# A change to a kernel

A Trainium2 kernel in raw Bass. Each change is traced through the code before it is run; then its result is given, and at the end why.

## The inputs

The reference program's inputs, by name, type and shape:

~~~text
x: float32 [32, 32, 512]
ctx_1024: float32 [32, 257, 512]
mask_BxS2_bf0: bool [32, 257]
L0_xattn_Wq: float32 [512, 1024]
L0_xattn_bq: float32 [1024]
L0_xattn_Wk: float32 [512, 1024]
L0_xattn_bk: float32 [1024]
L0_xattn_Wv: float32 [512, 1024]
L0_xattn_bv: float32 [1024]
L0_xattn_Wo: float32 [1024, 512]
L0_xattn_bo: float32 [512]
L0_attn_w_qkv: float32 [3072, 512]
L0_attn_w_gate: float32 [1024, 512]
L0_attn_w_out: float32 [512, 1024]
L0_ffn_gate_w: float32 [64, 512]
L0_ffn_w_gate: float32 [64, 384, 512]
L0_ffn_w_up: float32 [64, 384, 512]
L0_ffn_w_down: float32 [64, 512, 384]
L1_xattn_Wq: float32 [1024, 512]
L1_xattn_bq: float32 [1024]
L1_xattn_Wk: float32 [1024, 512]
L1_xattn_bk: float32 [1024]
L1_xattn_Wv: float32 [1024, 512]
L1_xattn_bv: float32 [1024]
L1_xattn_Wo: float32 [512, 1024]
L1_xattn_bo: float32 [512]
L1_attn_Wq: float32 [512, 512]
L1_attn_Wk: float32 [512, 512]
L1_attn_Wv: float32 [512, 512]
L1_attn_Wo: float32 [512, 512]
L1_ffn_W_experts: float32 [8, 512, 512]
L1_ffn_b_experts: float32 [8, 512]
L1_ffn_W_router: float32 [8, 512]
L1_ffn_b_router: float32 [8]
~~~

## The kernel

This version passes the check below. Parts that the changes do not touch are left out, as marked.

~~~python
import itertools
from contextlib import ExitStack, contextmanager
import concourse.bass as bass
from concourse import mybir
F32 = mybir.dt.float32
BF16 = mybir.dt.bfloat16
I32 = mybir.dt.int32
U32 = mybir.dt.uint32
U8 = mybir.dt.uint8
ALU = mybir.AluOpType
ACT = mybir.ActivationFunctionType
AX = mybir.AxisListType
P = 128
B, S, D = 32, 32, 512
TILES = B * S // P
SEQS = P // S
KD = D // P
NCTX = 257
TAIL = NCTX - S
H = 16
DH = 64
HD = H * DH
BANK = 512
EXPERTS, TOPK, CAP, INTER = 64, 8, 128, 384
EXPERTS1, TOPK1 = 8, 2
SLOTS = 4
ROUND = 8
TAILS = 6
EW = KD * INTER * 2 + INTER // P * D
MASKED = -1e30
EPS = 1e-5
INFO = 6
NOWHERE = 4096
UNSEEN = 1024
SPARSE = TILES - 1
PLACES = B * S
BLOCKS1 = SPARSE * P * TOPK1 // P + EXPERTS1 - 1
SPARE = (EXPERTS1 - 1) * P
# ... lines 39 to 44 stand in the diff
    def __init__(self):
        self.n, self.i, self.per = 0, None, 0
    def add(self, k=1):
        self.n += k
    def value(self, back=0):
        n = self.n - back
        return n if self.i is None else self.i * self.per + n
@contextmanager
def rounds(eng, n, per):
    starts = [c.n for c, _ in per]
    with eng.Fori(0, n) as i:
        for c, k in per:
            c.i, c.per = i, k
        yield i
    for (c, k), start in zip(per, starts):
        assert c.n == start + k, (c.n - start, k)
        c.i, c.per, c.n = None, 0, start + k * n
def wait(eng, sem, value):
    if not isinstance(value, int) or value > 0:
        eng.wait_ge(sem, value)
class Counts:
    def __init__(self):
        self.xn, self.proj, self.tp, self.p, self.sm = Count(), Count(), Count(), Count(), Count()
        self.s, self.o, self.ctxh = Count(), Count(), Count()
        self.e, self.gate, self.pt, self.sel, self.route = Count(), Count(), Count(), Count(), Count()
        self.vals, self.xn2, self.sel1, self.xr = Count(), Count(), Count(), Count()
        self.tail = [Count(), Count()]
        self.ctxT, self.ctxr = [Count(), Count()], [Count(), Count()]
class Attention:
    def __init__(self, name, dh, loads, cross=False, gated=False, rope=False):
        self.name, self.dh, self.loads = name, dh, loads
        self.cross, self.gated, self.rope = cross, gated, rope
        self.width = H * dh
        self.halves = self.width // BANK
        self.chunks = self.width // P
        self.parts = 1 if rope else 2
# ... lines 81 to 89 left out
def build(nc, t):
    with ExitStack() as ctx:
        def sb(name, words, dt=F32):
            return ctx.enter_context(nc.sbuf_tensor(name, [P, words], dt))[:, :]
        def sem(name):
            return ctx.enter_context(nc.semaphore(name))
        def carve(buf, base, *sizes):
            for n in sizes:
                assert base + n <= buf.shape[1], (base, n)
                yield buf[:, base:base + n]
                base += n
        x = sb("x", TILES * D)
        arena = sb("arena", 33280)
        work = sb("work", 14464)
        small = sb("small", 1240)
        ident = sb("ident", P)
        psum = ctx.enter_context(nc.psum_tensor("psum", [P, 8 * BANK], F32))[:, :]
        bank = [psum[:, n * BANK:(n + 1) * BANK] for n in range(8)]
        PROJ, SCORE, TP = 0, 2, 6
        W = KD * HD
        wq0, wk0, wv0, wo0 = carve(arena, 0, W, W, W, W)
        wgate0, wout0 = carve(arena, 0, W, W)
        wqkv0, bq0, bk0, bv0, bo0, bv0_group = carve(arena, 17408, 3 * W, HD // P, HD // P, HD, D, HD // 4)
        slots = list(carve(arena, 2 * W, *[EW] * SLOTS))
        wk1, wv1, qp, ut = carve(arena, 0, W, W, KD * H * P, KD * H * P)
        wo1, wq1, bo1 = carve(arena, 24576, W, W, D)
        W1 = KD * D
        awv1, rope, xn2 = carve(arena, 0, W1, 4 * D, TILES * D)
        awo1, awq1, awk1 = carve(arena, 26624, W1, W1, W1)
        (wexp1,) = carve(arena, 2 * W, EXPERTS1 * W1)
        xn, xnT = carve(work, 0, D, D)
        (ctxh, qT, kT, v, gT, oT, s, pT, tail0, tail1) = carve(
            work, 2 * D, D, HD, HD, HD, HD, HD, H * S, H * S, KD * TAIL, KD * TAIL)
        tail = [tail0, tail1]
        q, k = tail0[:, 0:D], tail1[:, 0:D]
        (vrw,) = carve(work, 9216, TILES * D)
        csum, vrest, vrestT, vrw_part = carve(work, 13312, KD * B, HD // 4, 2 * P, P)
        router0, tokens, tri, ones = carve(arena, 32768, KD * EXPERTS, TILES * 3, P // 2, P // 2)
# ... lines 128 to 133 stand in the diff
            arena, 29696, EXPERTS, EXPERTS, EXPERTS, TOPK, EXPERTS, EXPERTS, EXPERTS // 2, EXPERTS // 2, D, D, D)
        selb, cumb, slotinfo, tri, ones = (b.bitcast(BF16) for b in (selb, cumb, slotinfo, tri, ones))
        onehot, xg, xgT = [onehot0.bitcast(BF16), onehot1.bitcast(BF16)], [xg0, xg1], [xgT0, xgT1]
        hid, y = [hid0, hid1], [y0, y1]
        (q1, qT1, qk, p1, pT1, ctxT0, ctxr0, ctxT1, ctxr1, plast0, plast1, ctx_last, bq1, bk1, bv1) = carve(
            work, 2 * D, HD, HD, HD, SEQS * NCTX, 2 * SEQS * P, *[KD * NCTX, 2 * D] * 2, H * S, H * S, KD * B, HD, HD, HD // P)
        ctxT, ctxr, plast = [ctxT0, ctxT1], [ctxr0, ctxr1], [plast0, plast1]
        oT1 = qT1
        (alibi,) = carve(work, 2 * D, H * S)
        (xn2T, router1, brouter, iota8, ebase, blockno, blockrow, tri1, ones1, bexp, eqk) = carve(
            arena, 24576, D, KD * EXPERTS1, EXPERTS1, EXPERTS1, EXPERTS1, BLOCKS1 * EXPERTS1, BLOCKS1, P // 2, P // 2, D,
            TILES * TOPK1 * EXPERTS1)
        (xgk0, xgk1, xgk2, xgk3, xgkT0, xgkT1, yk0, yk1, yk2, wmat) = carve(
            work, 9480, D, D, D, D, D, D, D, D, D, TILES * S)
        (share,) = carve(arena, 0, TILES * TOPK1 * EXPERTS1)
        xgk, xgkT, yk, wT = [xgk0, xgk1, xgk2, xgk3], [xgkT0, xgkT1], [yk0, yk1, yk2], xn[:, 0:TILES * S]
        yg = list(carve(arena, 0, *[D] * (SPARSE * TOPK1)))
        (zeros,) = carve(work, 13900, D)
        tri1, ones1 = tri1.bitcast(BF16), ones1.bitcast(BF16)
        def some(n, at=[0]):
            at[0] += n
            assert at[0] <= 1240, at
            return small[:, at[0] - n:at[0]]
        stats, mv, var, half, root, step = some(6), some(2), some(1), some(1), some(1), some(1)
        mean1, root1 = some(TILES), some(TILES)
        negmax, total, inv, restp = some(H), some(H), some(H), some(H)
        blockmask, causal, rshare = some(S), some(S), some(TILES)
        keymask = some(TILES * S)
        keymask_u8 = some(TILES * S // 4)
        top, rsum, rinv = some(1), some(1), some(1)
        gidx, sidx, wslot = carve(keymask_u8, 2 * H, ROUND, ROUND, ROUND)
        fidx, empty, zero, held = some(1), some(1), some(1), some(1)
        ctok, crow, negc = some(H), some(H), some(SEQS)
        sums = restp[:, 0:SEQS]
        w12, slots1 = some(TILES * TOPK1), some(TILES * TOPK1)
# ... lines 169 to 171 left out
        both1, place_all, ystart = some(TOPK1 * EXPERTS1), some(TILES * TOPK1), some(EXPERTS1)
        yslots1 = some(TILES * TOPK1).bitcast(U32)
        pair1 = some(TOPK1)
        filled, upto0, upto1 = some(EXPERTS1), some(2 * EXPERTS1), some(2 * EXPERTS1)
        passed, blocke, blocks_ = wmat[:, 0:BLOCKS1 * EXPERTS1], some(BLOCKS1), some(BLOCKS1)
        wfrom, rowfrom = some(BLOCKS1).bitcast(I32), some(BLOCKS1).bitcast(I32)
        xn_d = nc.dram_tensor("xn_rows", (B * S, D), F32, kind="Internal").ap()
        x_d = nc.dram_tensor("x_rows", (B * S, D), F32, kind="Internal").ap()
        xs_d = nc.dram_tensor("expert_rows", (ROWS1, D), F32, kind="Internal").ap()
        y_d = nc.dram_tensor("expert_results", (BLOCKS1 * P, D), F32, kind="Internal").ap()
        vrw_d = nc.dram_tensor("rest_rows", (B, D), F32, kind="Internal").ap()
        s_x0, s_x = sem("x_tile0_loaded"), sem("x_loaded")
        s_ident, s_const = sem("identity_loaded"), sem("constants_loaded")
        s_w = {n: sem("loaded_" + n) for n in ("q0", "k0", "v0", "o0", "bias_qk0", "bias_vo0", "qkv0", "gate0", "out0", "tables0", "iota128",
                                         "k1", "v1", "q1", "o1", "ctx_last", "bias_q1", "bias1", "bo1", "rope", "alibi", "aq1", "ak1", "av1", "ao1",
                                         "tables1", "experts1")}
        s_ctxh, s_tail_used = sem("ctx_head_loaded"), sem("ctx_tail_summed")
        s_tail = [sem("ctx_tail_even_loaded"), sem("ctx_tail_odd_loaded")]
        s_vrw_d, s_vrw = sem("rest_rows_written"), sem("rest_rows_loaded")
        s_ready = sem("small_tables_ready")
        s_xn = sem("xn_ready")
        s_proj, s_proj_free = sem("projection_full"), sem("projection_taken")
        s_tp, s_tp_free = sem("transposed_full"), sem("transposed_taken")
        s_s, s_sm, s_p = sem("scores_full"), sem("scores_masked"), sem("probs_ready")
        s_gate = sem("gate_ready")
        s_e, s_pt = sem("exponentials_ready"), sem("probs_turned")
        s_o, s_o_ready = sem("output_full"), sem("output_ready")
        s_end = {n: sem("finished_" + n) for n in ("xattn0", "attn0", "moe0", "xattn1", "attn1")}
        s_out = sem("stored")
        s_xn_d, s_x_d, s_x_back = sem("xn_rows_written"), sem("x_rows_written"), [sem("x_tile0_back"), sem("x_back")]
        s_logit, s_exp, s_sel = sem("logits_ready"), sem("routing_exp_ready"), sem("choice_ready")
        s_ew = [sem(f"expert_weights_{j}") for j in range(SLOTS)]
        s_onehot, s_idx, s_slot = sem("onehot_ready"), sem("slots_full"), sem("slots_ready")
        s_gather = [sem("gathered_even"), sem("gathered_odd")]
        s_xgt, s_xgt_free = sem("slots_turned"), sem("slots_turned_taken")
# ... lines 207 to 212 stand in the diff
        s_wmat, s_final = sem("expert_shares_ready"), sem("tile_final")
        s_xr = sem("routed_rows_normalised")
        s_xn2, s_sel1, s_place1 = sem("rows_normalised"), sem("choice1_ready"), sem("places_ready")
        s_zeros, s_cleared, s_scat1 = sem("zeros_ready"), sem("expert_rows_cleared"), sem("expert_rows_scattered")
        s_table, s_whole, s_yplace = sem("block_table_ready"), sem("last_tile_final"), sem("result_places_ready")
        s_xg1 = [sem(f"block_rows_{j}") for j in range(AHEAD)]
        s_y1 = [sem(f"block_results_stored_{j}") for j in range(3)]
        s_bias, s_bias_taken = sem("bias_full"), sem("bias_taken")
        s_yg = [sem(f"results_gathered_{j}") for j in range(SPARSE)]
        xattn0 = Attention("xattn0", DH, {"q": "q0", "k": "k0", "v": "v0", "out": "o0"}, cross=True)
        attn0 = Attention("attn0", DH, {"q": "qkv0", "gate": "gate0", "out": "out0"}, gated=True)
        attn1 = Attention("attn1", D // H, {"q": "aq1", "k": "ak1", "v": "av1", "out": "ao1"}, rope=True)
        weights = {(attn1, "q"): awq1, (attn1, "k"): awk1, (attn1, "v"): awv1, (attn1, "out"): awo1, (xattn0, "q"): wq0, (xattn0, "k"): wk0, (xattn0, "v"): wv0,
                   (xattn0, "out"): wo0, (attn0, "gate"): wgate0, (attn0, "out"): wout0}
        for n, which in enumerate("qkv"):
            weights[attn0, which] = wqkv0[:, n * W:(n + 1) * W]
        block = ctx.enter_context(nc.Block())
        CROSS_PROJ = 3 + H // 2
        CROSS_TILE = CROSS_PROJ + SEQS * KD + 3
        CROSS_TP = 3 * SEQS + 2 + H // 2
        def pe_project(pe, c, emit, banks=2):
            wait(pe, s_proj_free, c.proj.value(banks - 1))
            emit(bank[PROJ + c.proj.n % banks]).then_inc(s_proj, 1)
            c.proj.add()
        def pe_project_act(pe, c, emit):
            wait(pe, s_tp_free, c.tp.value(1))
            emit(bank[TP + c.tp.n % 2]).then_inc(s_tp, 1)
            c.tp.add()
        def pe_transpose(pe, c, pieces):
            wait(pe, s_tp_free, c.tp.value(1))
            to = bank[TP + c.tp.n % 2]
            for j, src in enumerate(pieces):
                done = nc.tensor.transpose(to[:, j * P:(j + 1) * P], src, ident[:, :])
            done.then_inc(s_tp, 1)
            c.tp.add()
# ... lines 248 to 264 left out
        def router_logits(pe, c, turned):
            wait(pe, s_tp_free, turned)
            def emit(to):
                for j in range(KD):
                    done = nc.tensor.matmul(to[:, 0:EXPERTS], xrT[:, j * P:(j + 1) * P],
                                            router0[:, j * EXPERTS:(j + 1) * EXPERTS], start=(j == 0), stop=(j == KD - 1))
                return done
            pe_project(pe, c, emit)
        def slot_positions(pe, c):
            c.sel.add()
            wait(pe, s_sel, c.sel.value())
            def emit(to):
                nc.tensor.matmul(to[:, 0:EXPERTS], tri, selb, start=True, stop=False)
                return nc.tensor.matmul(to[:, 0:EXPERTS], ones, cumb, start=False, stop=True)
# ... lines 279 to 300 left out
        def attention_pe(pe, st, c, following=None, entered=False):
# ... lines 302 to 339 left out
            def scores(turned):
# ... lines 341 to 343 left out
                for ch in range(st.chunks):
                    for b in range(SEQS):
                        own = slice(ch * P + b * S, ch * P + (b + 1) * S)
                        for r in range(st.rows):
                            rows = slice(r * st.dh, (r + 1) * st.dh)
                            done = nc.tensor.matmul(bank[SCORE + r][b * S:(b + 1) * S, ch * S:(ch + 1) * S],
# ... lines 350 to 357 left out
            def values():
# ... lines 359 to 361 left out
                for ch in range(st.chunks):
                    for b in range(SEQS):
                        own = slice(b * S, (b + 1) * S)
                        for r in range(st.rows):
                            h, n = ch * st.rows + r, r * st.chunks + ch
                            done = nc.tensor.matmul(bank[SCORE + b][r * st.dh:(r + 1) * st.dh, ch * S:(ch + 1) * S],
# ... lines 368 to 504 left out
        def experts_pe(pe, c):
            def slots_of(e, r):
                wait(pe, s_onehot, ROUND * r + e + 1)
                wait(pe, s_slot, ROUND * r + e)
                info = slotinfo.rearrange("p (t e n) -> p t e n", t=TILES, e=EXPERTS)
                for j in range(TILES):
# ... lines 511 to 513 left out
                    else:
                        rhs = slotinfo[:, bass.ds(at * INFO + j * EXPERTS * INFO, INFO)]
                    done = nc.tensor.matmul(bank[7][:, 0:INFO], onehot[e % 2][:, j * CAP:(j + 1) * CAP], rhs,
                                            start=(j == 0), stop=(j == TILES - 1))
                done.then_inc(s_idx, 1)
            def turn(e, r):
                wait(pe, s_gather[e % 2], 64 * r + 16 * (e // 2) + 16)
                wait(pe, s_xgt_free, ROUND * r + e)
                for j in range(KD):
                    done = nc.tensor.transpose(bank[4][:, j * P:(j + 1) * P], xg[e % 2][:, j * P:(j + 1) * P], ident)
                done.then_inc(s_xgt, 1)
            def gate_up(e, r):
                wait(pe, s_ew[e % SLOTS], 32 * r + 16 * (e // SLOTS) + 16)
                wait(pe, s_xgt_free, ROUND * r + e + 1)
                for m in range(2):
                    w = slots[e % SLOTS][:, m * KD * INTER:(m + 1) * KD * INTER]
                    to = bank[e % 2 * 2 + m]
                    for n in range(INTER // P):
                        for j in range(KD):
                            at = j * INTER + n * P
                            done = nc.tensor.matmul(to[:, n * P:(n + 1) * P], w[:, at:at + P],
                                                    xgT[e % 2][:, j * P:(j + 1) * P], start=(j == 0), stop=(j == KD - 1))
                    done.then_inc([s_g, s_gu][m], 1)
            def down(e, r):
                wait(pe, s_h, ROUND * r + e + 1)
                w = slots[e % SLOTS][:, 2 * KD * INTER:]
                for j in range(INTER // P):
                    done = nc.tensor.matmul(bank[5 + e % 2], hid[e % 2][:, j * P:(j + 1) * P], w[:, j * D:(j + 1) * D],
                                            start=(j == 0), stop=(j == INTER // P - 1))
                done.then_inc(s_y, 1)
            for e in range(3):
                slots_of(e, 0)
            turn(0, 0)
            gate_up(0, 0)
            slots_of(3, 0)
            turn(1, 0)
            def eight(r, final):
                for e in range(ROUND):
                    if not (final and e >= ROUND - 1):
                        gate_up(e + 1, r)
                    if not (final and e >= ROUND - 2):
                        turn(e + 2, r)
                    if not (final and e >= ROUND - 4):
                        slots_of(e + 4, r)
                    down(e, r)
# ... lines 559 to 564 stand in the diff
            def project_q(behind):
                wait(pe, s_proj_free, c.proj.value(behind))
                w = wq1.rearrange("p (k n) -> p k n", k=KD)
                for half_ in range(2):
                    def emit(to):
                        for j in range(KD):
                            done = nc.tensor.matmul(to, xnT[:, j * P:(j + 1) * P], w[:, j, half_ * BANK:(half_ + 1) * BANK],
                                                    start=(j == 0), stop=(j == KD - 1))
                        return done
                    pe_project(pe, c, emit)
            def turn_q():
                for half_ in range(2):
                    wait(pe, s_proj_free, c.proj.value(1 - half_))
                    pe_transpose(pe, c, [q1[:, (half_ * 4 + j) * P:(half_ * 4 + j + 1) * P] for j in range(4)])
            def queries_wk():
                turned = c.tp.value(1), c.tp.value()
                for pair in range(H // 2):
                    if pair % 4 == 0:
                        wait(pe, s_tp_free, turned[pair // 4])
                    wait(pe, s_proj_free, c.proj.value(1))
                    wait(pe, s_tp_free, c.tp.value(1))
                    for j in range(KD):
                        at = pair * D + j * P
                        for off, to in ((0, bank[PROJ + c.proj.n % 2]), (DH, bank[TP + c.tp.n % 2])):
                            done = nc.tensor.matmul(to[:, j * P:(j + 1) * P], wk1[off:off + DH, at:at + P],
                                                    qT1[off:off + DH, pair * P:(pair + 1) * P], start=True, stop=True)
                            if j == KD - 1:
                                done.then_inc(s_tp if off else s_proj, 1)
                    c.proj.add()
                    c.tp.add()
            def scores(b, rows=range(4)):
                if rows[0] == 0:
                    c.ctxT[b % 2].add(16)
                    wait(pe, s_ctxT[b % 2], c.ctxT[b % 2].value())
                for rt in rows:
                    for j in range(KD):
                        done = nc.tensor.matmul(bank[SCORE + rt][:, 0:NCTX], qpv[:, j, b, rt * P:(rt + 1) * P],
# ... lines 602 to 623 left out
            def mix_last(turned):
# ... lines 625 to 632 left out
                pair = [bank[PROJ + (c.proj.n + j) % 2] for j in range(2)]
# ... lines 634 to 668 left out
            def tile(final):
# ... lines 670 to 674 left out
                turn_weights(lambda: None if final else pe_turn_xn(pe, c, 1))
                mix_last((c.tp.value(1), c.tp.value()))
                mixed = c.proj.value()
                if not final:
# ... lines 679 to 683 left out
                if not final:
# ... lines 685 to 703 left out
        def moe1_pe(pe, c, turned):
# ... lines 705 to 725 left out
            def biases(group):
                pe.wait_ge(s_bias_taken, 4 * group)
                for r in range(4):
                    own = slice(r * S, (r + 1) * S)
                    nc.tensor.matmul(bank[SCORE + r], wT[own, group * P:(group + 1) * P], bexp[own, :],
# ... lines 731 to 792 left out
        def dve_take(dve, c, op, banks=2):
            c.proj.add()
            wait(dve, s_proj, c.proj.value())
            op(bank[PROJ + (c.proj.n - 1) % banks]).then_inc(s_proj_free, 1)
# ... lines 797 to 804 left out
        def take_router_logits(dve, c):
            dve_take(dve, c, lambda src: nc.vector.tensor_copy(logit, src[:, 0:EXPERTS]))
            dve.drain()
            nc.vector.tensor_reduce(top, logit, AX.X, ALU.max, negate=True).then_inc(s_logit, 1)
        def choose_slots(dve, c):
# ... lines 810 to 819 left out
            nc.vector.tensor_single_scalar(selb, marked, 0.0, ALU.is_lt).then_inc(s_sel, 1)
            nc.vector.tensor_single_scalar(sel, marked, 0.0, ALU.is_lt)
# ... lines 822 to 825 left out
        def note_slots(dve, c, i):
            nc.vector.scalar_tensor_tensor(wsel, prob, rinv, sel, ALU.mult, ALU.mult)
            info = slotinfo[:, bass.ds(i * EXPERTS * INFO, EXPERTS * INFO)].rearrange("p (e n) -> p e n", n=INFO)
            place = tokens[:, bass.ds(i * 3, 3)]
            nc.vector.tensor_copy(info[:, :, 0:3], place.unsqueeze(1).broadcast_to([P, EXPERTS, 3]))
# ... lines 831 to 836 left out
            nc.vector.tensor_scalar(sel, sel, -float(UNSEEN), float(UNSEEN), ALU.mult, ALU.add)
            dve.drain()
            dve_take(dve, c, lambda src: nc.vector.tensor_tensor(posm[:, bass.ds(i * EXPERTS, EXPERTS)], src[:, 0:EXPERTS],
# ... lines 840 to 847 left out
        def choose_experts(dve, c, i):
# ... lines 849 to 862 left out
            nc.vector.tensor_tensor(own.rearrange("p (r e) -> p r e", r=TOPK1), iota8.unsqueeze(1).broadcast_to([P, TOPK1, EXPERTS1]),
                                    pair1.unsqueeze(2).broadcast_to([P, TOPK1, EXPERTS1]), ALU.is_equal)
# ... lines 865 to 880 left out
        def attention_dve(dve, st, c):
# ... lines 882 to 948 left out
            def turn_probs(i=None):
# ... lines 950 to 953 left out
                if st.cross:
                    nc.vector.scalar_tensor_tensor(total, restp, float(TAIL), total, ALU.mult, ALU.add)
# ... lines 956 to 980 left out
            def take_rest():
                dve_take(dve, c, lambda src: nc.vector.scalar_tensor_tensor(
                    vrest, bv0_group, float(TAIL), src[:, 0:HD // 4], ALU.mult, ALU.add))
# ... lines 984 to 1098 left out
                with rounds(dve, TILES - 4, counts + [(c.route, 1)]) as i:
                    tile(i + 2, route=i + 1)
                tile(TILES - 2, ln=False, route=TILES - 3)
                take_out()
                normalise_routed(dve, TILES - 2)
                for half_ in range(2):
                    add_to_x(TILES - 1, half_)
                dve.drain()
                nc.vector.tensor_copy(step, step).then_inc(s_end["attn0"], 1)
                normalise_last(dve)
                return
            with rounds(dve, TILES - 3, counts) as i:
                tile(i, tails=TAILS)
            tile(TILES - 3, rest=True)
            tile(TILES - 2)
            take_out()
            for half_ in range(2):
                add_to_x(TILES - 1, half_)
            dve.drain()
            nc.vector.tensor_copy(step, step).then_inc(s_end[st.name], 1)
        def route_dve(dve, c):
            for i in (TILES - 2, TILES - 1):
                take_router_logits(dve, c)
                choose_slots(dve, c)
                note_slots(dve, c, i)
            dve.drain()
        def experts_dve(dve, c):
            posv = posm.rearrange("p (t e) -> p t e", t=TILES)
            def ask(e, r):
                wait(dve, s_idx, ROUND * r + e - 1)
                at = ROUND * r + e
                if isinstance(at, int):
                    place = posv[:, :, at:at + 1]
                else:
                    place = posm[:, bass.ds(at, (TILES - 1) * EXPERTS + 1)][:, 0::EXPERTS].unsqueeze(2)
# ... lines 1134 to 1140 stand in the diff
                src = bank[7]
                nc.vector.tensor_copy(fidx, src[:, 0:1])
                nc.vector.tensor_scalar(empty, src[:, 2:3], -float(NOWHERE), float(NOWHERE), ALU.mult, ALU.add)
                nc.vector.tensor_copy(wslot[:, n:n + 1], src[:, 3:4])
                dve.drain()
                nc.vector.scalar_tensor_tensor(fidx, src[:, 1:2], float(P), fidx, ALU.mult, ALU.add)
# ... lines 1147 to 1152 stand in the diff
                wait(dve, s_gtanh, ROUND * r + e + 1)
                nc.vector.scalar_tensor_tensor(gtanh, gtanh, 1.0, bank[e % 2 * 2][:, 0:INTER], ALU.add, ALU.mult)
                dve.drain()
                wait(dve, s_gu, ROUND * r + e + 1)
                nc.vector.scalar_tensor_tensor(hid[e % 2], gtanh, 0.5, bank[e % 2 * 2 + 1][:, 0:INTER],
                                               ALU.mult, ALU.mult).then_inc(s_h, 1)
            def take_down(e, r):
                wait(dve, s_scatter, 128 * r + 16 * (e - 2) + 16)
                wait(dve, s_y, ROUND * r + e + 1)
                nc.vector.tensor_scalar(y[e % 2], bank[5 + e % 2], wslot[:, e % ROUND:e % ROUND + 1], None,
                                        ALU.mult).then_inc(s_y_ready, 1)
            dve.wait_ge(s_w["iota128"], 16)
            for e in range(4):
                ask(e, 0)
# ... lines 1167 to 1176 stand in the diff
                eight(r, False)
            eight(EXPERTS // ROUND - 1, True)
        def cross_dve(dve, c):
            qpv = qp.rearrange("p (c b h n) -> p c b h n", c=KD, b=SEQS, h=H)
            utv = ut.rearrange("p (c h b n) -> p c h b n", c=KD, h=H, b=SEQS)
            def take_q():
                for half_ in range(2):
                    part = slice(half_ * BANK, (half_ + 1) * BANK)
                    dve_take(dve, c, lambda src: nc.vector.scalar_tensor_tensor(
                        q1[:, part], src, DH ** -0.5, bq1[:, part], ALU.mult, ALU.add))
            def keys_bias():
                dve.drain()
                nc.vector.tensor_tensor(qk, q1, bk1, ALU.mult)
                dve.drain()
                nc.vector.tensor_reduce(ctok, qk.rearrange("p (h n) -> p h n", h=H), AX.X, ALU.add)
                dve.drain()
                for b in range(SEQS):
                    for n in range(4):
                        nc.vector.tensor_copy(crow[n * S:(n + 1) * S, b * 4:b * 4 + 4], ctok[b * S:(b + 1) * S, n::4])
            def take_queries():
                for h in range(0, H, 2):
                    dve_take(dve, c, lambda src: nc.vector.tensor_copy(
                        qpv[:, :, :, h, :], src.rearrange("p (c b n) -> p c b n", c=KD, b=SEQS)))
            def maxima(b):
                for rt in range(4):
                    c.s.add()
                    wait(dve, s_s, c.s.value())
                    nc.vector.tensor_reduce(negmax[:, rt:rt + 1], bank[SCORE + rt][:, 0:NCTX], AX.X, ALU.max, negate=True)
                dve.drain()
                cb = crow[:, b * 4:b * 4 + 4]
                nc.vector.tensor_tensor(negc, negmax[:, 0:4], cb, ALU.subtract)
                dve.drain()
                nc.vector.tensor_tensor(negc, negc, cb, ALU.add).then_inc(s_sm, 1)
            def normalise():
                c.e.add(4)
# ... lines 1212 to 1219 left out
                for j in chunks:
                    last = ctx_last[:, bass.ds(i * SEQS + j * B + b, 1)]
                    dve_take(dve, c, lambda src: nc.vector.scalar_tensor_tensor(
                        utv[:, j, :, b, :], plast[b % 2].rearrange("p (h n) -> p h n", h=H), last,
                        src.rearrange("p (h n) -> p h n", h=H), ALU.mult, ALU.add))
            def take_heads(half_):
                part = slice(half_ * BANK, (half_ + 1) * BANK)
                dve_take(dve, c, lambda src: nc.vector.tensor_tensor(
                    oT1[:, part].rearrange("p (n c) -> p n c", n=4), src.rearrange("p (n c) -> p n c", n=4),
                    bv1[:, 4 * half_:4 * half_ + 4].unsqueeze(2).broadcast_to([P, 4, P]), ALU.add))
            def add_to_x(i):
                xt = x[:, bass.ds(i * D, D)]
                dve_take(dve, c, lambda src: nc.vector.tensor_tensor(xt, xt, src, ALU.add))
                dve.drain()
                nc.vector.tensor_tensor(xt, xt, bo1, ALU.add)
                measure(dve, i)
            def tile(i, final):
                for b in range(SEQS - 1):
                    maxima(b + 1)
                    take_mix(b, i, (0, 1))
                    normalise()
                    take_mix(b, i, (2, 3))
                if not final:
                    dve_take_xn(dve, c, 1)
                take_mix(SEQS - 1, i, range(KD))
                if not final:
                    take_q()
                    take_queries()
                    keys_bias()
                take_heads(0)
                if not final:
                    maxima(0)
                take_heads(1)
                if not final:
                    normalise()
# ... lines 1255 to 1260 stand in the diff
            dve.drain()
            dve_take_xn(dve, c, 1)
            take_q()
            take_queries()
            dve.wait_ge(s_w["bias1"], 16 * 2)
            keys_bias()
            maxima(0)
            normalise()
            dve.wait_ge(s_x_back[1], 16)
            layernorm(dve, 1)
            dve.wait_ge(s_w["bo1"], 16)
            dve.wait_ge(s_w["ctx_last"], 16)
            with rounds(dve, TILES - 1, [(c.proj, CROSS_TILE), (c.s, 4 * SEQS), (c.e, 4 * SEQS), (c.p, 4 * SEQS)]) as i:
                tile(i, False)
            tile(TILES - 1, True)
            dve.drain()
            nc.vector.tensor_copy(step, step).then_inc(s_end["xattn1"], 1)
        def moe1_dve(dve, c):
            def block_table():
                src = []
                dve_take(dve, c, lambda at: nc.vector.tensor_scalar(filled.bitcast(I32), at[:, 0:EXPERTS1], float(P - 1), None, ALU.add))
                dve.drain()
                nc.vector.tensor_single_scalar(filled.bitcast(I32), filled.bitcast(I32), 7, ALU.logical_shift_right)
                dve.drain()
                nc.vector.tensor_copy(place1, filled.bitcast(I32))
                dve.drain()
                nc.vector.tensor_copy(upto0[:, EXPERTS1:], place1)
                a, b = upto0, upto1
                for step_ in (1, 2, 4):
                    dve.drain()
                    nc.vector.tensor_tensor(b[:, EXPERTS1:], a[:, EXPERTS1:], a[:, EXPERTS1 - step_:2 * EXPERTS1 - step_], ALU.add)
                    a, b = b, a
                dve.drain()
                pv = passed.rearrange("p (k e) -> p k e", e=EXPERTS1)
                nc.vector.tensor_tensor(pv, blockno.rearrange("p (k e) -> p k e", e=EXPERTS1),
# ... lines 1296 to 1303 left out
                nc.vector.tensor_scalar(wfrom, blocke, float(EXPERTS1 - 1), float(W1), ALU.min, ALU.mult)
                nc.vector.scalar_tensor_tensor(blocke, blocke, float(PLACES), blockrow, ALU.mult, ALU.add)
                dve.drain()
                nc.vector.scalar_tensor_tensor(rowfrom, blocks_, -float(P), blocke, ALU.mult, ALU.add)
# ... lines 1308 to 1310 left out
                nc.vector.scalar_tensor_tensor(ystart, ystart, float(P), ebase, ALU.mult, ALU.subtract).then_inc(s_table, 1)
# ... lines 1312 to 1341 left out
            def take_biases(group):
                for r in range(4):
                    dve.wait_ge(s_bias, 4 * group + r + 1)
                    to = row(4 * group + r)
                    nc.vector.tensor_tensor(to, to, bank[SCORE + r], ALU.add).then_inc(s_bias_taken, 1)
# ... lines 1347 to 1375 left out
        def act_take(act, c, to, tanh=False, scale=None):
            c.tp.add()
            wait(act, s_tp, c.tp.value())
            src = bank[TP + (c.tp.n - 1) % 2][:, 0:to.free_size()]
# ... lines 1380 to 1386 left out
        def take_routed(act, c, i, rows=xr):
# ... lines 1388 to 1390 left out
            act.dma_start(x_d[bass.ds(i * P, P), :], x[:, bass.ds(i * D, D)]).then_inc(s_x_d, 16)
# ... lines 1392 to 1493 left out
        def experts_act(act, c):
            def turned(e, r):
                wait(act, s_xgt, ROUND * r + e + 1)
                nc.scalar.copy(xgT[e % 2], bank[4]).then_inc(s_xgt_free, 1)
            def tanh(e, r):
                wait(act, s_h, ROUND * r + e)
                wait(act, s_g, ROUND * r + e + 1)
                nc.scalar.activation(gtanh, bank[e % 2 * 2][:, 0:INTER], ACT.Tanh, scale=0.5).then_inc(s_gtanh, 1)
# ... lines 1502 to 1504 left out
            def eight(r, final):
                for e in range(ROUND):
                    if not (final and e >= ROUND - 1):
                        tanh(e + 1, r)
                    if not (final and e >= ROUND - 2):
                        turned(e + 2, r)
            with act.Fori(0, EXPERTS // ROUND - 1) as r:
                eight(r, False)
            eight(EXPERTS // ROUND - 1, True)
        def cross_act(act, c):
# ... lines 1515 to 1518 left out
            def take_queries():
                for h in range(1, H, 2):
                    c.tp.add()
                    wait(act, s_tp, c.tp.value())
                    src = bank[TP + (c.tp.n - 1) % 2]
                    nc.scalar.copy(qpv[:, :, :, h, :], src.rearrange("p (c b n) -> p c b n", c=KD, b=SEQS)).then_inc(s_tp_free, 1)
            def exps():
                c.sm.add()
                wait(act, s_sm, c.sm.value())
                for rt in range(4):
                    nc.scalar.activation(p1[:, rt * NCTX:(rt + 1) * NCTX], bank[SCORE + rt][:, 0:NCTX], ACT.Exp,
                                         bias=negc[:, rt:rt + 1], accum_out=sums[:, rt:rt + 1]).then_inc(s_e, 1)
            def tile(final):
# ... lines 1532 to 1536 left out
                if not final:
# ... lines 1538 to 1595 left out
        def _(pool):
# ... lines 1597 to 1610 left out
            def scatter(e, r):
                pool.wait_ge(s_y_ready, ROUND * r + e + 1)
                wait(pool, s_scatter, 128 * r + 16 * e)
                hold()
                pool.indirect_dma_start(x_d, bass.IndirectOffsetOnAxis(
                    ap=sidx.bitcast(U32)[:, e % ROUND:e % ROUND + 1], axis=0), y[e % 2], None,
                    bounds_check=B * S - 1, oob_is_err=False, compute_op=ALU.add).then_inc(s_scatter, 16)
            def eight(r, final):
                for e in range(ROUND):
                    if not (final and e >= ROUND - 3):
# ... lines 1621 to 1627 left out
            with rounds(pool, EXPERTS // ROUND - 2, [(holds, 2 * ROUND)]) as r:
                eight(r + 1, False)
            eight(EXPERTS // ROUND - 1, True)
            pool.wait_ge(s_scatter, 16 * EXPERTS)
# ... lines 1632 to 1650 left out
        def _(sp):
# ... lines 1652 to 1682 left out
                for m in range(TAILS):
                    sp.wait_ge(s_tail_used, i * TAILS + m + 1)
                    load_tail(m, i * TAILS + m + 2)
            load_next_head(1, xattn0.first_proj)
            load_tails(0)
            with sp.Fori(1, TILES - 3) as i:
                load_next_head(i + 1, i * xattn0.per_proj + 4)
                load_tails(i)
            load_next_head(TILES - 2, (TILES - 3) * xattn0.per_proj + 4)
            load(wqkv0, "qkv0", 3 * KD, s_w["qkv0"])
            load_next_head(TILES - 1, (TILES - 2) * xattn0.per_proj + 5)
            sp.wait_ge(s_proj_free, (TILES - 2) * xattn0.per_proj + 7)
            for g in range(4):
                sp.dma_start(vrw_d[:, g * P:(g + 1) * P], vrw_part[g * B:(g + 1) * B, :]).then_inc(s_vrw_d, 16)
            sp.wait_ge(s_vrw_d, 16 * 4)
            for b in range(SEQS):
                sp.dma_start(vrw[b * S:(b + 1) * S, :].rearrange("p (t d) -> p t d", t=TILES),
                             vrw_d[b::SEQS, :].unsqueeze(0).broadcast_to([S, TILES, D])).then_inc(s_vrw, 16)
            sp.wait_ge(s_proj, (TILES - 1) * xattn0.per_proj + 5)
            load(wgate0, "gate0", KD, s_w["gate0"])
            load(wout0, "out0", HD // P, s_w["out0"])
            sp.wait_ge(s_end["xattn0"], 1)
            load(router0, "router0", KD, s_w["tables0"])
            for to, name in ((tokens, "tokens"), (tri, "tri"), (ones, "ones")):
                sp.dma_start(to, t[name]).then_inc(s_w["tables0"], 16)
            sp.dma_start(iota128, t["iota128"]).then_inc(s_w["iota128"], 16)
            for j in range(SLOTS):
                if j == 2:
                    sp.wait_ge(s_end["attn0"], 1)
                sp.dma_start(slots[j], t["experts0"][j * P:(j + 1) * P, :]).then_inc(s_ew[j], 16)
            with sp.Fori(1, EXPERTS // SLOTS) as r:
                for j in range(SLOTS):
                    sp.wait_ge(s_y, r * 4 - 3 + j)
                    sp.dma_start(slots[j], t["experts0"][bass.ds((r * SLOTS + j) * P, P), :]).then_inc(s_ew[j], 16)
            sp.wait_ge(s_onehot, EXPERTS)
# ... lines 1718 to 1729 stand in the diff
                sp.dma_start(ctxr[b % 2].rearrange("p (c d) -> p c d", c=2),
                             t["ctx"][bass.ds(seq, 1), 0:2 * P, :].rearrange("o (c p) d -> (o p) c d", p=P)).then_inc(s_ctxr[b % 2], 16)
            before = TILES * (xattn0.per_proj + attn0.per_proj) + 3 + CROSS_PROJ
            mixed = [KD, 2 * KD, 3 * KD, 4 * KD + 1]
            taken0 = before + (TILES - 1) * CROSS_TILE + SEQS * KD + 3 + TILES * attn1.per_proj + FIRST1
            turned0 = TILES * (xattn0.per_tp + attn0.per_tp + CROSS_TP + attn1.per_tp)
            before_s = TILES * (xattn0.rows + attn0.rows)
            def load_ctx(b, i):
                if isinstance(i, int) and b < 2:
                    load_columns(b, i * SEQS + b)
                    load_rows(b, i * SEQS + b)
                    return
                sp.wait_ge(s_s, (i * SEQS + b - 1) * 4 + before_s)
                load_columns(b, i * SEQS + b)
                sp.wait_ge(s_proj, i * CROSS_TILE + before + mixed[b - 2] if b >= 2
                           else (i - 1) * CROSS_TILE + before + mixed[b + 2])
                load_rows(b, i * SEQS + b)
            def clear(i):
                sp.dma_start(xs_d[bass.ds(i * (ROWS1 // TILES), ROWS1 // TILES), :].rearrange("(p r) d -> p r d", p=P),
                             zeros.unsqueeze(1).broadcast_to([P, ROWS1 // TILES // P, D])).then_inc(s_cleared, 16)
            load_ctx(0, 0)
            load_ctx(1, 0)
            sp.dma_start(x[:, D:].rearrange("p (t d) -> p t d", t=TILES - 1),
                         x_d[P:, :].rearrange("(t p) d -> p t d", p=P)).then_inc(s_x_back[1], 16)
            load(wo1, "o1", HD // P, s_w["o1"])
            load_row(bo1, "bo1", s_w["bo1"])
            load_ctx(2, 0)
            sp.wait_ge(s_zeros, 1)
            clear(0)
            load_ctx(3, 0)
            with sp.Fori(1, TILES) as i:
                load_ctx(0, i)
                load_ctx(1, i)
                load_ctx(2, i)
                clear(i)
# ... lines 1765 to 1806 left out
def kernel(**inputs):
# ... lines 1808 to 1844 left out
    arrays.update({
        "experts0": np.concatenate([by_partition(transposed(a["L0_ffn_" + n])) for n in ("w_gate", "w_up", "w_down")], axis=1),
        "router0": transposed(a["L0_ffn_gate_w"]),
        "iota128": np.tile(np.arange(CAP, dtype=np.float32), (P, 1)),
# ... lines 1849 to 1875 left out
~~~

## The check

Each version is built for the chip and then run in the instruction-level simulator with its race detector on. The run must end, and the outputs must be finite and agree with the reference within bounds. A version can fail by a data race, a semaphore race, a deadlock, NaN or inf, wrong values, a read of memory that it has not written, or a refusal by the build. The simulator fills memory that was never written with NaN and refuses most reads of bytes that still belong to an earlier tile.

## Change 1, to the kernel above

~~~diff
--- before.py
+++ after.py
@@ -39,6 +39,7 @@
 ROWS1 = 9 * PLACES
 FIRST1 = 2
 AHEAD = 4
+LATE = 2
 SHARES = [-0.5 ** (13 / 27), 0.5 ** (4 / 9), -0.5 ** (1 / 3)]
 SEED = float(0x5F3759DF) - 13 / 27 * 2.0 ** 23 - 2.0 ** 31
 class Count:
@@ -128,6 +129,7 @@
         (posm,) = carve(work, 2 * D, TILES * EXPERTS)
         (slotinfo,) = carve(work, 7680, TILES * EXPERTS * INFO // 2)
         (iota128,) = carve(work, 14080, CAP)
+        onehotT = list(carve(work, 9216, *[CAP] * LATE))
         (onehot0, onehot1, xg0, xg1, xgT0, xgT1, gtanh, hid0, hid1, y0, y1) = carve(
             work, 3 * D, TILES * CAP // 2, TILES * CAP // 2, D, D, D, D, INTER, INTER, INTER, D, D)
         (logit, prob, sel, ranked, wsel, marked, selb, cumb, xr, xr_last, xrT) = carve(
@@ -207,6 +209,7 @@
         s_g, s_gu, s_gtanh, s_h = sem("gate_full"), sem("up_full"), sem("expert_tanh_ready"), sem("hidden_ready")
         s_y, s_y_ready = sem("down_full"), sem("down_ready")
         s_scatter = sem("scattered")
+        s_onehotT, s_late = sem("late_onehot_ready"), sem("late_rows_full")
         s_ctxT = [sem("ctx_columns_even"), sem("ctx_columns_odd")]
         s_ctxr = [sem("ctx_rows_even"), sem("ctx_rows_odd")]
         s_held = sem("held")
@@ -559,6 +562,11 @@
             with pe.Fori(0, EXPERTS // ROUND - 1) as r:
                 eight(r, False)
             eight(EXPERTS // ROUND - 1, True)
+            pe.wait_ge(s_onehotT, LATE)
+            for n in range(LATE):
+                pe.wait_ge(s_y_ready, EXPERTS - LATE + n + 1)
+                done = nc.tensor.matmul(bank[4], onehotT[n], y[n], start=(n == 0), stop=(n == LATE - 1))
+            done.then_inc(s_late, 1)
         def cross_pe(pe, c):
             qpv = qp.rearrange("p (c b n) -> p c b n", c=KD, b=SEQS)
             utv = ut.rearrange("p (c h n) -> p c h n", c=KD, h=H)
@@ -1134,7 +1142,7 @@
                 nc.vector.tensor_tensor(onehot[e % 2].rearrange("p (t n) -> p t n", t=TILES),
                                         iota128.unsqueeze(1).broadcast_to([P, TILES, CAP]),
                                         place.broadcast_to([P, TILES, CAP]), ALU.is_equal).then_inc(s_onehot, 1)
-            def answer(e, r):
+            def answer(e, r, late=False):
                 n = e % ROUND
                 wait(dve, s_scatter, 128 * r + 16 * (e - ROUND) + 16)
                 wait(dve, s_idx, ROUND * r + e + 1)
@@ -1147,6 +1155,12 @@
                 nc.vector.tensor_tensor(wslot[:, n:n + 1], src[:, 4:5], wslot[:, n:n + 1], ALU.add)
                 dve.drain()
                 nc.vector.tensor_copy(gidx.bitcast(U32)[:, n:n + 1], fidx)
+                if late:
+                    nc.vector.tensor_tensor(fidx, fidx, empty, ALU.add)
+                    dve.drain()
+                    nc.vector.tensor_scalar(onehotT[n % LATE], iota128, fidx, None, ALU.is_equal).then_inc(s_onehotT, 1)
+                    nc.vector.tensor_scalar(empty, fidx, float(P), float(NOWHERE), ALU.is_lt, ALU.mult)
+                    dve.drain()
                 nc.vector.tensor_tensor(sidx.bitcast(U32)[:, n:n + 1], fidx, empty, ALU.add)
                 nc.vector.tensor_tensor(wslot[:, n:n + 1], src[:, 5:6], wslot[:, n:n + 1], ALU.add).then_inc(s_slot, 1)
             def silu_up(e, r):
@@ -1167,10 +1181,13 @@
                 answer(e, 0)
             def eight(r, final):
                 for e in range(ROUND):
-                    silu_up(e, r)
+                    if not (final and e == ROUND - 1):
+                        silu_up(e, r)
                     if not (final and e >= ROUND - 4):
                         ask(e + 4, r)
-                        answer(e + 4, r)
+                        answer(e + 4, r, final and e + 4 >= ROUND - LATE)
+                    if final and e == ROUND - 2:
+                        silu_up(e + 1, r)
                     take_down(e, r)
             eight(0, False)
             with dve.Fori(1, EXPERTS // ROUND - 1) as r:
@@ -1255,6 +1272,8 @@
                     layernorm(dve, (i + 2) % TILES)
                 add_to_x(i)
             dve.wait_ge(s_x_back[0], 16)
+            dve.wait_ge(s_late, 1)
+            nc.vector.tensor_tensor(x[:, 0:D], x[:, 0:D], bank[4], ALU.add)
             layernorm(dve, 0)
             dve.wait_ge(s_w["bias_q1"], 16)
             nc.vector.tensor_scalar(bq1, bq1, DH ** -0.5, None, ALU.mult)
@@ -1718,12 +1737,14 @@
             load(wq1, "q1", KD, s_w["q1"])
             load(wk1, "k1", HD // P, s_w["k1"])
             load(wv1, "v1", KD, s_w["v1"])
-            sp.wait_ge(s_scatter, 16 * EXPERTS)
-            sp.dma_start(x[:, 0:D], x_d[0:P, :]).then_inc(s_x_back[0], 16)
             load_row(bq1, "bq1", s_w["bias_q1"])
             sp.dma_start(ctx_last, t["ctx_last"]).then_inc(s_w["ctx_last"], 16)
             load_row(bk1, "bk1", s_w["bias1"])
             sp.dma_start(bv1, t["bv1"]).then_inc(s_w["bias1"], 16)
+            sp.wait_ge(s_scatter, 16 * (EXPERTS - LATE))
+            sp.dma_start(x[:, 0:D], x_d[0:P, :]).then_inc(s_x_back[0], 16)
+            sp.wait_ge(s_late, 1)
+            sp.wait_ge(s_scatter, 16 * EXPERTS)
             def load_columns(b, seq):
                 sp.dma_start(ctxT[b % 2], t["ctxT"][bass.ds(seq * P, P), :]).then_inc(s_ctxT[b % 2], 16)
             def load_rows(b, seq):
~~~

### Trace

1. Hunks, in order.
- `LATE = 2`: a constant.
- `onehotT`: two 128-word pieces of `work` at 9216.
- `s_onehotT`, `s_late`: two semaphores.
- PE: after the last `eight`, two matmuls into `bank[4]`.
- `answer`: a `late` branch on `fidx`, `empty`, `onehotT`.
- DVE `eight`: the last `silu_up` goes ahead of `take_down(6)`.
- `cross_dve`: `x[:, 0:D]` gains `bank[4]`.
- SP: four loads no longer wait for the scatters; the tile 0 load waits for 62 of 64; then `s_late` and all 64.

2. Space of `onehotT`, words 9216..9472. `slotinfo` holds 8*64*6/2 = 1536 words from 7680, so it ends at 9216. `y1` ends at 6784, and `iota128` starts at 14080. `vrw` and `tail1` cover the place, but belong to xattn0 and attn0, ended before. In cross1, `ctxT1` is 8200..9228 and `ctxr1` 9228..10252, both over `onehotT`. They are loaded by `load_ctx(1, 0)`, behind `sp.wait_ge(s_late, 1)`, after the PE has read. No overlap in time.

3. Which answers are late? In the final round r = 7, e = 0..3 answers 4..7; `e + 4 >= ROUND - LATE` holds for 6 and 7, experts 62 and 63. `n % LATE` is 0 and 1. Earlier rounds pass False. `s_onehotT` ends at 2, the value PE waits for.

4. Arithmetic of the late branch. `fidx` is the token number, `empty` is 4096 for an empty slot. The preceding `dve.drain()` covers the inputs of `fidx + empty`. After a drain, `onehotT[slot, token] = (iota128 == fidx)` marks rows 0..127, with a legal [P, 1] scalar. Token 5: one in column 5, `empty` = 4096, `sidx` = 4101, outside `B * S - 1`, so dropped. Token 700: no one, `empty` = 0, `sidx` = 700. Empty slot: 4096, no one, dropped. Each contribution lands exactly once. The drain before `sidx` orders `empty`.

5. The matmul gives the transpose of `onehotT[n]` times `y[n]`: [token, D] from [slot, token] and [slot, D], 512 fp32 columns, one bank, start then stop. Expert 62 lies in `y[62 % 2]` = `y[0]`, 63 in `y[1]`. `s_y_ready` is waited at 63 and 64. The weights are already in `y` through `wslot`. Right operands.

6. Is `bank[4]` free? Its earlier user is `turn`, read by ACT's `nc.scalar.copy(xgT[e % 2], bank[4])`. `gate_up(7)` waits `s_xgt_free` = 64, before the late matmuls on the same queue. Afterwards cross `scores` uses `bank[SCORE + 2]` = bank 4; those scores need q from `layernorm(dve, 0)`, which follows the DVE add. No collision.

7. Does the moved `silu_up(7)` break a hidden order? DVE order becomes silu 6, silu 7, down 6, down 7. `down(7)` writes bank 6, last read by `take_down(5)`, still earlier than `silu_up(7)`. `hid[1]` was read by `down(5)`, whose `s_y` `take_down(5)` waited for. Deadlock: silu 7 needs `tanh(7)` (`s_h` = 63 from silu 6) and `gate_up(7)`, which PE issues before `down(6)`. `turn(7)` and `turned(7)` come in iteration 5. Expert 63's weights wait for `s_y` = 15*4 - 3 + 3 = 60. Nothing waits in a circle.

8. End of the chain: `take_down(7)` waits `s_scatter` = 896 + 80 + 16 = 992, scatters through 61. PE's late wait depends on it, DVE's `s_late` wait on PE. SP's waits come after the tile load. This drains.

9. Can `s_scatter >= 992` be met by the wrong increments? `scatter(e)` first waits for `128 * r + 16 * e`; scatter 62 waits for 992 itself, so only scatters 0..61 can bring the count there. As the Trainium skill states, the full count means the data has landed. No mixed increments.

10. The tile 0 load reads `x_d[0:P, :]` while scatters 62 and 63 may run. By step 4 their indices below 128 have become at least 4096 and are dropped, so they touch rows 128..1023 only. The bytes are disjoint. Whether the detector goes by real rows or by the whole `x_d` operand is not shown; this stays a risk.

11. What did the old full wait protect besides? In-flight scatters read `y0` 5760..6272, `y1` to 6784 and `sidx`. Cross1 writers early on: `q1` 1024..2048, `qT1` ..3072, `qk` ..4096, none over `y`. `pT1` 5124..6148 covers part of `y0`, but it needs scores, which need `s_ctxT`, loaded behind `s_scatter` = 1024. `ctxT0` 6148..7176 likewise. `qp` covers expert weight slots; PE's downs precede `s_late`, which DVE waits for, and ACT's share follows from q.

12. Moved loads: `ctx_last` 11276..11404, `bq1` ..12428, `bk1` ..13452, `bv1` ..13460. In moe0 no printed buffer lies in 9472..14080; `vrw` and `csum` belong to xattn0 and attn0, and SP has waited for `s_end["attn0"]`. `wo1`, over slot 3, stays after the full wait.

13. New DVE add: `bank[4]` is the one PSUM input, and `x` the other; `s_x_back[0]` and `s_late` are both waited. Next, `layernorm(dve, 0)` reads this x with no drain printed between. The Trainium skill states that the engine's own flush does not make a same-engine read after write safe. The body of `layernorm` is left out. `add_to_x` writes `xt` and calls `measure(dve, i)` directly, so `measure` has to drain first; whether `layernorm` begins likewise is unseen, so no fault can be shown.

14. Semaphores remain within the 256 on the core, of which some are reserved. Later use of stale tile 0 rows in `x_d`: the printed reader afterwards takes `x_d[P:, :]` only.

15. Weighing: values, counts, banks and overlaps all agree. The riskiest new access is the load of `x_d[0:P, :]` beside the last two scatters, closed by `nc.vector.tensor_scalar(empty, fidx, float(P), float(NOWHERE), ALU.is_lt, ALU.mult)`. Second is the missing drain in step 13. If either fails, it shows as a data race. The forecast is a pass.

Verdict before the run: it passes the check (chance of passing: 69 in 100).

### Result

The version passed the check. It also gave the right result on a Trainium2 chip.

## Why change 1 passed

A near version failed with a data race:

~~~text
RaceCondition: Single-core race (core 0)
WRITE(work) without proper synchronization with prior op READ(work) which is PE instruction #6403, but this WRITE is only synchronized with PE instructions through #6402. The current op is SDMA packets on HWDGE queue of SP (qSPDynamicHW) engines 0,1,2,3,4,5,6,7,8,9,10,11,12,13,14,15 (#142 on engine 0).
Prior Instruction I-3499 :  PE Matmult wait:S[down_ready]>=63 out=[dt.float32@psum_set+2048:[[4096, 128], [1, 512]]] in=[dt.float32@work_set+5760:[[14464, 128], [1, 512]], dt.float32@work_set+14208:[[14464, 128], [1, 128]]] start_tensor_calc=True stop_tensor_calc=False tile_size=(128, 128) tile_position=(0, 0) 
[cut]
~~~

From that version to this one:

~~~diff
--- before.py
+++ after.py
@@ -129,6 +129,6 @@
         (posm,) = carve(work, 2 * D, TILES * EXPERTS)
         (slotinfo,) = carve(work, 7680, TILES * EXPERTS * INFO // 2)
-        (iota128, onehotT0, onehotT1) = carve(work, 14080, CAP, CAP, CAP)
-        onehotT = [onehotT0, onehotT1]
+        (iota128,) = carve(work, 14080, CAP)
+        onehotT = list(carve(work, 9216, *[CAP] * LATE))
         (onehot0, onehot1, xg0, xg1, xgT0, xgT1, gtanh, hid0, hid1, y0, y1) = carve(
             work, 3 * D, TILES * CAP // 2, TILES * CAP // 2, D, D, D, D, INTER, INTER, INTER, D, D)
@@ -1744,4 +1744,5 @@
             sp.wait_ge(s_scatter, 16 * (EXPERTS - LATE))
             sp.dma_start(x[:, 0:D], x_d[0:P, :]).then_inc(s_x_back[0], 16)
+            sp.wait_ge(s_late, 1)
             sp.wait_ge(s_scatter, 16 * EXPERTS)
             def load_columns(b, seq):
~~~

The weak place is not the DRAM rows but `work`. The late matmuls read `y[0]` (words 5760..6272), `y[1]` (6272..6784) and `onehotT` on PE. SP later loads `ctxT0` into 6148..7176, and `ctxT1` and `ctxr1` into 8200..10252. The wait `sp.wait_ge(s_scatter, 16 * EXPERTS)` orders those loads after the Pool scatters and, through `s_y_ready`, after DVE. It does not order them after the late matmuls on PE, because no scatter waits for those; it reaches PE only as far as the work that the last scatters needed, which the message gives as #6402. `sp.wait_ge(s_late, 1)` does: the increment sits on the second matmul, and the Trainium skill says matmuls complete in program order.

The near version lacked that wait. Its message names the first late matmul (`S[down_ready]>=63`, reading `work_set+5760` and `work_set+14208`) and an SP DMA ordered only through #6402. The write's address is not given. Likely it is `load_columns(0, ...)`, meeting `y0` in words 6148..6272; no printed SP load after the scatter wait at that point reaches 14208.

That version's `onehotT` at 14208..14464 also overlapped `zeros` (13900..14412), whose writer is left out. The move to 9216 removes that overlap (likely a second hazard, not run alone). The deciding rule comes from the code and the message: a wait covers only the instructions that its increments are ordered after, not everything on the engines that issued them.

The trace in hindsight. The forecast was right. Step 2 decided most: it used `sp.wait_ge(s_late, 1)` for `onehotT` against the context loads. Step 11 left a gap: it counted only in-flight scatters as readers of `y` and closed `ctxT0` with `s_scatter` = 1024. The late matmuls read `y` too, and only `s_late` covers them, as the near run shows. So step 15 ranked the `x_d` load first and missed the tighter spot. The pass settles the doubts of step 10 (no race reported between the tile 0 load and scatters 62 and 63) and step 13, which rested on the left-out `layernorm` body; the correct run on the chip adds to that without proving the drain.

To carry over. When a change gives a buffer a new reader on another engine, recheck every later overwrite of those bytes: an old wait that covered the former readers need not cover the new one.
